# A change to a kernel

A Trainium2 kernel in raw Bass. Each change is traced through the code before it is run; then its result is given, and at the end why.

## The inputs

The reference program's inputs, by name, type and shape:

~~~text
x: float32 [2, 1024, 256]
ctx_1024: float32 [2, 77, 256]
mask_BxS2_ik0: int32 [2, 77]
g_xattn: float32 [1]
g_ffn: float32 [1]
L0_xattn_q_w: float32 [256, 256]
L0_xattn_q_b: float32 [256]
L0_xattn_k_w: float32 [256, 256]
L0_xattn_k_b: float32 [256]
L0_xattn_v_w: float32 [256, 256]
L0_xattn_v_b: float32 [256]
L0_ffn_gate_w: float32 [256, 8]
L0_ffn_w1: float32 [8, 256, 1024]
L0_ffn_w2: float32 [8, 1024, 256]
~~~

## The kernel

This version passes the check below. Parts that the changes do not touch are left out, as marked.

~~~python
from contextlib import ExitStack
import concourse.bass as bass
from concourse import mybir
F32 = mybir.dt.float32
F16 = mybir.dt.float16
BF16 = mybir.dt.bfloat16
I32 = mybir.dt.int32
ACT = mybir.ActivationFunctionType
ALU = mybir.AluOpType
AX = mybir.AxisListType
P = 128
MB = 128
EPS = 1e-5
WSCALE = 256.0
QSCALE = 16.0
MASKED = -1.0e30
UNROLL = 4
def at(t, n=1):
    return bass.ds(t, n)
def flamingo_moe_block(nc, x, ctxT, mask, g_xattn, g_ffn, wqT, q_b, wkT, k_b, wvT, v_b, gate_w, w1, w2, out):
    B, L, D = x.shape
    LK = mask.shape[1]
    H, HD = 16, D // 16
    E, _, F = w1.shape
    NT = B * L // P
    TB = L // P
    KD = D // P
    KF = F // P
    HG = P // HD
    NG = H // HG
    RG = 4
    PW = 2 * LK
    SW = 2 * PW
    HR = H // RG
    HK = H * LK
    NC = -(-HK // P)
    TAIL = HK - (NC - 1) * P
    VW = HD + 1
    CH = 3
    head0 = [min(P * c // LK, H - CH) for c in range(NC)]
    NP = B * L * 2 // (2 * MB)
    NU = 2 * NP + E - 1
    NJ = NP + E - 1
    units = [[2 * i, 2 * i + 1] if i < NP else [NP + i] for i in range(NJ)]
    first_unit = [u[0] for u in units] + [NU]
    first_step = [KF * MB // 512 * u for u in first_unit]
    sent = [MB // P * sum(len(units[n]) for n in range(i % 2, i + 1, 2)) * 16 for i in range(NJ)]
    RW = D + 1 + E
    TOK = slice(D, D + 1)
    WTS = slice(D + 1, RW)
    NS = 4
    CAP = B * L + MB
    DUMP = (E - 1) * CAP + B * L
    GT = UNROLL
    CONSTS = 11
    POOL_LOW = (1,)
    PIECE = 256
    WCH = 4 * E
    LG = SW
    xs = nc.dram_tensor("token_rows", [E * CAP, RW], I32).ap()
    with ExitStack() as ctx:
        def sb(name, shape, dt):
            return ctx.enter_context(nc.sbuf_tensor(name, shape, dt))
        def ps(name, shape, dt=F32):
            return ctx.enter_context(nc.psum_tensor(name, shape, dt))
        def sem(name):
            return ctx.enter_context(nc.semaphore(name))
        X = sb("X", [P, NT, D], F32)
        W = sb("W", [P, WCH + 2, 2, F], F16)
        Wf = W[:, :, :, :].rearrange("p n s f -> p (n s f)").bitcast(F32).rearrange("p (n f) -> p n f", f=F)
        We = W[:, 0:WCH, :, :].rearrange("p (e c) s f -> p e c s f", c=4)
        kbd = sb("kbd", [P, B, NG, 2, PW], F16)
        vbd = sb("vbd", [P, B, NC, CH * VW], F32)
        prob = sb("prob", [P, 2, HK], F32)
        probT = sb("probT", [P, NC * P], F32)
        rows = sb("rows", [P, 2 * GT, RW], F32)
        xn = sb("xn", [P, 2, D], F32)
        xnT = sb("xnT", [P, 2, 2, KD, P], F16)
        qT = sb("qT", [P, 2, 2, NG, P], F16)
        att = sb("att", [P, D], F32)
        xn2T = sb("xn2T", [P, 2, D], F32)
        wqs = sb("wqs", [P, 2, KD, D], F16)
        lent = {"probT": [probT[:, :], 0],
                "prob": [prob[:, :, :].rearrange("p a b -> p (a b)"), 0]}
        def setup_view(n, where="probT"):
            room, o = lent[where]
            lent[where][1] = o + n
            assert o + n <= room.shape[1]
            return room[:, o:o + n]
        wk = setup_view(KD * D, "prob").rearrange("p (k n) -> p k n", k=KD)
        wv = setup_view(KD * D, "prob").rearrange("p (k n) -> p k n", k=KD)
        cT = setup_view(KD * B * LK).rearrange("p (k n) -> p k n", k=KD)
        vaug = setup_view(B * H * VW).rearrange("p (b h w) -> p b h w", b=B, h=H)
        spread = setup_view(LK + P)
        maski = setup_view(B * LK).bitcast(I32).rearrange("p (b k) -> p b k", b=B)
        vb = setup_view(D, "prob")
        wq = setup_view(KD * D, "prob").rearrange("p (k n) -> p k n", k=KD)
        kTf = setup_view(NG * B * LK, "prob").rearrange("p (g n) -> p g n", g=NG)
        kTs = setup_view(NG * B * LK, "prob").bitcast(F16).rearrange("p (s g n) -> p s g n", s=2, g=NG)
# ... lines 100 to 119 left out
        yb = rows[:, 4:8, 0:D].rearrange("p (a h) d -> p a h d", a=2)
        gate = sb("gate", [P, KD, E], F32)
        ident = sb("ident", [P, P], F32)
        wscale = sb("wscale", [P, 1], F32)
        ident16 = sb("ident16", [P, P], F16)
        before = sb("before", [P, P], BF16)
# ... lines 126 to 135 left out
        iota_i = rows[:, :, :].rearrange("p a d -> p (a d)")[:, 0:2 * NU].bitcast(I32).rearrange("p (s j) -> p s j", s=2)
        stat1 = xn2T[:, :, :].rearrange("p a d -> p (a d)")[:, 0:NT * 6].rearrange("p (t s) -> p t s", t=NT)
        mv1 = sb("mv1", [P, NT, 2], F32)
        ve1 = sb("ve1", [P, NT], F32)
# ... lines 140 to 147 left out
        rstd2 = sb("rstd2", [P, 2, 1], F32)
        logit = sb("logit", [P, NT, E], F32)
        rt = {n: sb("rt_" + n, [P, GT, E], F32) for n in
              ("shift", "exp", "p", "eq", "c", "p2", "rank", "s1", "s2", "w1", "w2")}
# ... lines 152 to 177 left out
        pT = ps("pT", [P, 512])
        pS = ps("pS", [P, 4, 512])
        pP = ps("pP", [P, 2, 512])
        pO = ps("pO", [P, 512])
        pQ = pT[:, NG * P:2 * NG * P]
        pK = pS[:, 2, 0:NG * B * LK]
        pR = pS[:, 3, LG:LG + (GT + 1) * E]
        hbank = [pS[:, i, :] for i in range(4)]
        ybank = [pP[:, 0, :], pP[:, 1, :]]
        tbank = [pT[:, :], pO[:, :]]
        x_in = [sem(f"x_in{i}") for i in range(4)]
        wq_in = sem("wq_in")
        kv_in = sem("kv_in")
        small_in = sem("small_in")
        gate_in = sem("gate_in")
        mask_in = sem("mask_in")
        gains_in = sem("gains_in")
        const_made = sem("const_made")
        ident_made = sem("ident_made")
        chunk_made = sem("chunk_made")
# ... lines 198 to 225 left out
        s_ps = sem("s_ps")
        max_done = sem("max_done")
        shift_done = sem("shift_done")
        prob_ready = sem("prob_ready")
        pt_ps = sem("pt_ps")
        pt_sb = sem("pt_sb")
        o_ps = sem("o_ps")
        rsum_done = sem("rsum_done")
        att_done = sem("att_done")
# ... lines 235 to 243 left out
        xn2T_sb = sem("xn2T_sb")
        logit_ps = sem("logit_ps")
        logit_sb = sem("logit_sb")
# ... lines 247 to 276 left out
        x1_sent = sem("x1_sent")
        def some(count):
            return not isinstance(count, int) or count > 0
        def attention_steps(eng, step):
            for s in range(NT + 2 * UNROLL):
                step(s, s % UNROLL, s // UNROLL - 2 if s > 2 * UNROLL and s % UNROLL > 0 else None)
        def live(t):
            return not isinstance(t, int) or 0 <= t < NT
        def late(t):
            return isinstance(t, int) and t >= NT - GT
        def batch_of(eng, t):
            return t // TB if isinstance(t, int) else eng.snap(t // TB)
        block = ctx.enter_context(nc.Block())
        @block.sync
        def _(sp):
# ... lines 292 to 303 left out
            def load_expert(e):
                if some(e * 16):
                    sp.wait_ge(w_in[0], e * 16)
                sp.dma_start(Wf[:, at(e * 4 + 2, 2), :], w1r[:, at(e), :, :].rearrange("p o k f -> p (o k) f")
                             ).then_inc(w_in[0], 16)
                if some(e * 16):
                    sp.wait_ge(w_in[1], e * 16)
                sp.dma_start(Wf[:, at(e * 4 + 4, 2), :].rearrange("p c (f d) -> p c f d", d=D),
                             w2r[:, at(e), :, :, :].rearrange("p o c f d -> p (o c) f d")).then_inc(w_in[1], 16)
            load_expert(0)
            with sp.Fori(1, E) as e:
# ... lines 315 to 322 left out
            for e in range(E):
                sp.reg_load(r, padi[0:1, e:e + 1])
                sp.dma_start(xs[at(sp.snap(r, min_val=0, max_val=(E - 1) * CAP + B * L), MB), :], zrows.bitcast(I32)).then_inc(pads_sent, 16)
            sp.wait_ge(pads_sent, 16 * E)
            sp.wait_ge(blk_ready, 3)
            for k in range(GT):
                sp.wait_ge(rows_sent[k], 32 * (NT // GT))
            for i in range(NJ):
# ... lines 331 to 333 left out
                for h, n in enumerate(units[i]):
                    sp.reg_load(r, blk_r[0:1, n:n + 1])
                    sp.dma_start(xb[:, i % 2, h, :].bitcast(I32), xs[at(sp.snap(r, min_val=0, max_val=DUMP), MB), :]).then_inc(xb_in[i % 2], 16)
            sp.wait_ge(x1_sent, 16 * NT)
            for a in range(2):
                sp.wait_ge(y_out[a], sent[NJ - 1 if (NJ - 1) % 2 == a else NJ - 2])
        @block.gpsimd
        def _(pool):
            pool.memset(ident[:, :], 0.0).then_inc(const_made, 1)
            pool.memset(ident16[:, :], 0.0).then_inc(const_made, 1)
            pool.memset(neghalf[:, :], -0.5).then_inc(const_made, 1)
            pool.memset(ones[:, :], 1.0).then_inc(const_made, 1)
            pool.memset(wscale[:, :], WSCALE).then_inc(const_made, 1)
            pool.memset(before[:, :], 1.0).then_inc(const_made, 1)
            pool.memset(headm[:, :, :], 1.0).then_inc(const_made, 1)
            pool.memset(chunkm[:, :, :], 1.0).then_inc(const_made, 1)
            pool.memset(spread[0:LK, :], 0.0).then_inc(const_made, 1)
            pool.memset(vaug[0:LK, :, :, HD:VW], 1.0).then_inc(const_made, 1)
            pool.memset(count[:, :], 0.0).then_inc(const_made, 1)
            pool.wait_ge(const_made, CONSTS)
            for t in (ident, ident16):
                pool.affine_select(out=t[:, :], in_=t[:, :], compare_op=ALU.not_equal, fill=1.0, base=0,
# ... lines 356 to 388 left out
            def inverse_deviation(c):
                q = slice(c * NT // 4, (c + 1) * NT // 4)
                pool.wait_ge(mv1_done, (c + 1) * NT // 4)
                pool.tensor_scalar(ve1[:, q], mv1[:, q, 1], EPS, None, ALU.add).then_inc(ve1_done, 1)
                pool.wait_ge(ve1_done, c + 1)
                pool.tensor_tensor(rstd1[:, q], ve1[:, q], neghalf[:, q], ALU.pow).then_inc(rstd1_done, 1)
# ... lines 395 to 403 left out
            def stand_in_rows():
                pool.wait_ge(w_lo, WCH)
                pool.memset(zrows, 0.0).then_inc(zero_made, 1)
                pool.memset(upto[:, :, :], 1.0).then_inc(zero_made, 1)
                pool.wait_ge(zero_made, 2)
                pool.affine_select(out=upto[:, :, :], in_=upto[:, :, :], compare_op=ALU.is_ge, fill=0.0, base=0,
                                   pattern=[[1, E], [-1, E]], channel_multiplier=0).then_inc(zero_made, 1)
                pool.iota(zrows[:, TOK].bitcast(I32), pattern=[[0, 1]], base=B * L, channel_multiplier=1).then_inc(zero_made, 1)
                pool.wait_ge(zero_made, 4)
                pool.dma_start(xs[DUMP:DUMP + MB, :], zrows.bitcast(I32)).then_inc(dump_sent, 16)
                pool.dma_start(out[B * L:B * L + P, :], zrows[:, 0:D]).then_inc(dump_sent, 16)
            def scatter(k, g):
                for c in range(2):
                    pool.indirect_dma_start(
                        out=xs[:, :], out_offset=bass.IndirectOffsetOnAxis(ap=sloti[:, g % 2, c, k:k + 1], axis=0),
                        in_=rows[:, g % 2 * GT + k, :].bitcast(I32), in_offset=None).then_inc(rows_sent[k], 16)
            def step(s, u, grp):
# ... lines 421 to 434 left out
                if u == 0 and s >= 3 * GT:
                    pool.wait_ge(xn2_ready, min(s - GT, NT))
                    scatter(2, s // GT - 3)
                    scatter(3, s // GT - 3)
# ... lines 439 to 469 left out
        def _(act):
# ... lines 471 to 474 left out
            act.dma_start(maski[:, :, :], mask.rearrange("(o b) k -> o b k", o=1).broadcast_to([P, B, LK])).then_inc(mask_in, 16)
            act.dma_start(gate[:, :, :], gate_w.rearrange("(k p) e -> p k e", p=P)).then_inc(gate_in, 16)
            act.wait_ge(gains_in, 32)
            act.activation(gains[:, 2:4], gains[:, 0:2], ACT.Tanh).then_inc(tanh_done, 1)
# ... lines 479 to 489 left out
            def step(s, u, grp):
                def probabilities_out(t, r):
                    act.wait_ge(pt_ps, t * 3 + r + 1)
                    if r == 0:
                        if some(t):
                            act.wait_ge(o_ps, t)
                    lo_c, hi_c = 4 * r, min(4 * r + 4, NC)
                    full = hi_c if hi_c < NC else NC - 1
                    last = act.activation(probT[:, lo_c * P:full * P], pP[:, r % 2, 0:(full - lo_c) * P], ACT.Copy)
                    if hi_c == NC:
                        last = act.activation(probT[0:TAIL, full * P:NC * P],
                                              pP[0:TAIL, r % 2, (full - lo_c) * P:(NC - lo_c) * P], ACT.Copy)
                    last.then_inc(pt_sb, 1)
                def weight_high(c):
                    act.activation(W[:, at(s * 2 + c), 0, :].rearrange("p o f -> p (o f)"),
                                   Wf[:, at(s * 2 + c + 2), :].rearrange("p o f -> p (o f)"),
                                   ACT.Copy, scale=WSCALE).then_inc(w_hi, 1)
                if live(s - 3):
                    probabilities_out(s - 3, 0)
                    probabilities_out(s - 3, 1)
                t, a = s - 5, (u + 1) % 2
                if live(t):
                    act.wait_ge(xn2T_ps, t + 1)
                    if some(t - 1):
                        act.wait_ge(logit_ps, t - 1)
                    act.activation(xn2T[:, a, :], pT[:, 0:D], ACT.Copy).then_inc(xn2T_sb, 1)
                if live(s - 3):
                    probabilities_out(s - 3, 2)
                t, a = s, u % 2
                if live(t):
                    act.wait_ge(xnT_ps, t + 1)
                    if some(t - 1):
                        act.wait_ge(q_ps, t - 1)
                    act.activation(xnT[:, a, 0, :, :], pT[:, 0:KD * P].rearrange("p (k n) -> p k n", k=KD),
                                   ACT.Copy).then_inc(xnT_hi, 1)
                if live(s):
                    act.wait_ge(w_in[u % 2], s * 8 + 16 - u % 2 * 8)
                    if some(s * 2):
                        n = act.snap(s * 2)
                        act.wait_ge(const_made, CONSTS)
                        act.wait_ge(w_lo, n)
                    weight_high(1)
                    weight_high(0)
                if grp is not None and u == 1:
                    act.wait_ge(route_done, grp * 26 + 2)
                    act.activation(rt["exp"][:, :, :], rt["shift"][:, :, :], ACT.Exp).then_inc(exp_ready, 1)
                t, a = s - 2, u % 2
                if live(t):
                    act.wait_ge(shift_done, t * 2 + 2)
                    act.activation(prob[:, a, :], prob[:, a, :], ACT.Exp,
                                   scale=float(HD) ** -0.5 / QSCALE).then_inc(prob_ready, 1)
                t, a = s, u % 2
                if live(t):
                    act.wait_ge(q_ps, t + 1)
                    if some(t - 1):
                        act.wait_ge(s_ps, t - 1)
                    for g in range(NG):
                        act.activation(qT[:, a, 0, g, :], pQ[:, g * P:(g + 1) * P], ACT.Identity,
                                       bias=qb16[:, g:g + 1]).then_inc(q_hi, 1)
                if live(s):
                    n = act.snap(s * 2 + 2)
                    act.wait_ge(const_made, CONSTS)
                    act.wait_ge(w_hi, n)
                    for c in (1, 0) if u in POOL_LOW else (1,):
                        last = act.activation(Wf[:, at(s * 2 + c + 2), :].rearrange("p o f -> p (o f)"),
                                              Wf[:, at(s * 2 + c + 2), :].rearrange("p o f -> p (o f)"),
                                              ACT.Copy, scale=WSCALE)
                    last.then_inc(w_scaled, 1)
            attention_steps(act, step)
            def gelu(i):
                for n in range(first_step[i], first_step[i + 1]):
                    act.wait_ge(h_ps, n + 1)
                    if n + 1 > NS:
                        act.wait_ge(h_lo, n + 1 - NS)
                    act.activation(hid[:, n % NS, :], hbank[n % NS][:, 0:512], ACT.Gelu_apprx_tanh,
                                   scale=1.0 / WSCALE).then_inc(h_act, 1)
            def y_copy(i):
                act.wait_ge(h_used, first_step[i + 1])
                act.wait_ge(meta_done, 3 * (i + 1))
                if i > 1:
                    act.wait_ge(y_out[i % 2], sent[i - 2])
                for h, n in enumerate(units[i]):
                    act.activation(yb[:, i % 2, h, :], ybank[i % 2][:, h * D:(h + 1) * D], ACT.Copy,
                                   scale=blk_w[:, n:n + 1]).then_inc(y_sb, 1)
            def x_high(i):
                n = len(units[i]) * D
                act.wait_ge(xbT_ps, i + 1)
                if i > 1:
                    act.wait_ge(h_ps, first_step[i - 1])
                act.activation(xbT[:, i % 2, 0:n], tbank[i % 2][:, 0:n], ACT.Copy).then_inc(xbT_hi, 1)
# ... lines 580 to 589 left out
        def _(pe):
            pe.wait_ge(kv_in, 64)
            for g in range(NG):
                for k in range(KD):
                    mm = pe.matmul(pK[:, g * B * LK:(g + 1) * B * LK], wk[:, k, g * P:(g + 1) * P], cT[:, k, :],
                                   start=(k == 0), stop=(k == KD - 1))
            mm.then_inc(k_ps, 1)
            for b in range(B):
                for k in range(KD):
                    mm = pe.matmul(pS[0:LK, b, 0:D], cT[:, k, b * LK:(b + 1) * LK], wv[:, k, :],
                                   start=(k == 0), stop=(k == KD - 1))
            mm.then_inc(v_ps, 1)
            pe.wait_ge(vaug_done, B)
            pe.wait_ge(chunk_made, -(-(LK + P) // LK))
            pe.wait_ge(const_made, CONSTS)
            for c in range(NC):
                r0 = P * c % LK
                o = c % (NC // 2) * B * CH * VW
                mm = pe.matmul(pP[:, c // (NC // 2), o:o + B * CH * VW].rearrange("p (b n) -> p b n", b=B),
                               spread[0:LK, r0:r0 + P],
                               vaug[0:LK, :, head0[c]:head0[c] + CH, :].rearrange("p b h w -> p b (h w)"),
                               start=True, stop=True)
            mm.then_inc(vc_ps, 1)
            pe.wait_ge(ident_made, 2)
            pe.wait_ge(wq_lo, 1)
            pe.wait_ge(k_sb, NG)
            def step(s, u, grp):
                tp, ap = s - 3, (u + 1) % 2
                def probabilities(r):
                    if some(tp * 3 + max(r - 1, 0)):
                        pe.wait_ge(pt_sb, tp * 3 + max(r - 1, 0))
                    for c in range(4 * r, min(4 * r + 4, NC)):
                        n = P if c < NC - 1 else TAIL
                        mm = pe.transpose(pP[0:n, r % 2, (c - 4 * r) * P:(c - 4 * r + 1) * P],
                                          prob[:, ap, c * P:c * P + n], ident[:, :])
                    mm.then_inc(pt_ps, 1)
                def values(r):
                    pe.wait_ge(pt_sb, tp * 3 + r + 1)
                    for c in range(4 * r, min(4 * r + 4, NC)):
                        n = P if c < NC - 1 else TAIL
                        mm = pe.matmul(pO[:, head0[c] * VW:(head0[c] + CH) * VW], probT[0:n, c * P:(c + 1) * P],
                                       vbd[0:n, at(b), c, :].rearrange("p o n -> p (o n)"),
                                       start=(c == 0), stop=(c == NC - 1), skip_group_check=True)
                    return mm
                if live(tp):
                    b = batch_of(pe, tp)
                    if isinstance(tp, int) and tp == 0:
                        pe.wait_ge(vbd_done, 2 * B)
                    pe.wait_ge(prob_ready, tp + 1)
                    probabilities(0)
                    probabilities(1)
                t, r = s - 5, (s - 5) % (2 * GT)
                if live(t):
                    pe.wait_ge(xn2_ready, t + 1)
                    pe.wait_ge(xnT_lo, min(s, NT) if isinstance(s, int) else s)
                    if some(NG * min(s, NT) if isinstance(s, int) else NG * s):
                        pe.wait_ge(q_lo, NG * min(s, NT) if isinstance(s, int) else NG * s)
                    for k in range(KD):
                        mm = pe.transpose(pT[:, k * P:(k + 1) * P], rows[:, r, k * P:(k + 1) * P], ident[:, :])
                    mm.then_inc(xn2T_ps, 1)
                if live(tp):
                    if some(tp):
                        pe.wait_ge(att_done, tp)
                    values(0)
                    probabilities(2)
                t, a = s, u % 2
                if live(t):
                    pe.wait_ge(xn_ready, t + 1)
                    if some(t - 4):
                        pe.wait_ge(xn2T_sb, t - 4)
                    if some(t):
                        pe.wait_ge(xnT_lo, t)
                    if some(NG * t):
                        pe.wait_ge(q_lo, NG * t)
                    for k in range(KD):
                        mm = pe.transpose(pT[:, k * P:(k + 1) * P], xn[:, a, k * P:(k + 1) * P], ident[:, :])
                    mm.then_inc(xnT_ps, 1)
                if live(tp):
                    values(1)
                    values(2).then_inc(o_ps, 1)
                t, a = s, u % 2
                if live(t):
                    pe.wait_ge(xnT_lo, t + 1)
                    for g in range(NG):
                        for n, (ws, k, xp) in enumerate([(ws, k, xp) for k in range(KD)
                                                         for ws, xp in ((0, 0), (0, 1), (1, 0))]):
                            mm = pe.matmul(pQ[:, g * P:(g + 1) * P], wqs[:, ws, k, g * P:(g + 1) * P],
                                           xnT[:, a, xp, k, :], start=(n == 0), stop=(n == 3 * KD - 1))
                    mm.then_inc(q_ps, 1)
                if grp is not None and u == 2:
                    pe.wait_ge(pick_ready, grp + 1)
                    pe.wait_ge(shift_done, 2 * min(s - 1, NT) if isinstance(s, int) else (s - 1) * 2)
                    for k in range(GT + 1):
                        for m in range(min(k, GT)):
                            mm = pe.matmul(pR[:, k * E:(k + 1) * E], ones[:, :], pick16[:, m, :],
                                           start=(m == 0), stop=(k == GT and m == GT - 1))
                        if k < GT:
                            mm = pe.matmul(pR[:, k * E:(k + 1) * E], before[:, :], pick16[:, k, :],
                                           start=(k == 0), stop=True)
                    mm.then_inc(rank_ps, 1)
                t, a = s - 5, (u + 1) % 2
                if live(t):
                    pe.wait_ge(xn2T_sb, t + 1)
                    if isinstance(t, int) and t == 0:
                        pe.wait_ge(gate_in, 16)
                    pe.wait_ge(shift_done, 2 * min(s - 1, NT) if isinstance(s, int) else (s - 1) * 2)
                    if some(t):
                        pe.wait_ge(logit_sb, t)
                    for k in range(KD):
                        mm = pe.matmul(pS[:, 2, LG:LG + E], xn2T[:, a, k * P:(k + 1) * P], gate[:, k, :],
                                       start=(k == 0), stop=(k == KD - 1))
                    mm.then_inc(logit_ps, 1)
                t, a = s - 1, (u + 1) % 2
                if live(t):
                    b = batch_of(pe, t)
                    if isinstance(t, int) and t == 0:
                        pe.wait_ge(kbd_done, B * NG * 2)
                        pe.wait_ge(mask_done, 1)
                    pe.wait_ge(q_lo, NG * (t + 1))
                    if some(t * 2):
                        pe.wait_ge(shift_done, t * 2)
                    for r in range(RG):
                        pe.matmul(pS[:, r, 0:SW], ones[r * 32:r * 32 + 1, :],
                                  maskrow[r * 32:r * 32 + 1, at(b), :, :].rearrange("p b o k -> p (b o) k").broadcast_to([1, HR, LK]),
                                  start=True, stop=False)
                    for qs, ks in ((0, 0), (0, 1), (1, 0)):
                        for g in range(NG):
                            for r in range(RG):
                                mm = pe.matmul(pS[:, r, g * PW:(g + 1) * PW], qT[r * 32:(r + 1) * 32, a, qs, g, :],
                                               kbd[r * 32:(r + 1) * 32, at(b), g, ks, :].rearrange("p o n -> p (o n)"),
                                               start=False, stop=(qs == 1 and g == NG - 1))
                    mm.then_inc(s_ps, 1)
            attention_steps(pe, step)
            pe.wait_ge(blk_ready, 3)
            pe.wait_ge(w_lo, WCH)
            ereg = pe.alloc_register("block_expert")
            def load_x(i):
                w = len(units[i]) * P
                pe.wait_ge(xb_in[i % 2], sent[i])
                if i > 1:
                    pe.wait_ge(xbT_sb, i - 1)
                for h in range(len(units[i])):
                    for k in range(KD):
                        mm = pe.transpose(tbank[i % 2][:, k * w + h * P:k * w + (h + 1) * P],
                                          xb[:, i % 2, h, k * P:(k + 1) * P], ident[:, :])
                mm.then_inc(xbT_ps, 1)
            def expert_of(i):
                pe.reg_load(ereg, blk_e[0:1, i:i + 1])
                return pe.snap(ereg, min_val=0, max_val=E - 1)
            def up(i):
                w = len(units[i]) * P
                per = 512 // w
                e = expert_of(i)
                xT = xbT[:, i % 2, 0:2 * KD * w].rearrange("p (s k n) -> p s k n", s=2, k=KD)
                pe.wait_ge(xbT_sb, i + 1)
                for s in range(first_step[i], first_step[i + 1]):
                    if s + 1 > NS:
                        pe.wait_ge(h_act, s + 1 - NS)
                    for m in range(per):
                        f = (s - first_step[i]) * per + m
                        for n, (k, ws, xp) in enumerate([(k, ws, xp) for k in range(KD)
                                                         for ws, xp in ((0, 0), (0, 1), (1, 0))]):
                            mm = pe.matmul(hbank[s % NS][:, m * w:(m + 1) * w],
                                           We[:, at(e), k, ws, f * P:(f + 1) * P].rearrange("p o n -> p (o n)"),
                                           xT[:, xp, k, :], start=(n == 0), stop=(n == 3 * KD - 1))
                    mm.then_inc(h_ps, 1)
            def down(i):
                w = len(units[i]) * P
# ... lines 758 to 761 left out
                for s in range(first_step[i], first_step[i + 1]):
                    pe.wait_ge(h_lo, s + 1)
                    for m in range(per):
                        f = (s - first_step[i]) * per + m
                        for hp, ws in ((0, 0), (1, 0), (0, 1)):
                            for h in range(len(units[i])):
                                mm = pe.matmul(ybank[i % 2][:, h * D:(h + 1) * D],
                                               hidS[:, s % NS, hp, m * w + h * P:m * w + (h + 1) * P],
                                               We[:, at(e), 2 + f // (KF // 2), ws, f % (KF // 2) * D:(f % (KF // 2) + 1) * D
                                                  ].rearrange("p o n -> p (o n)"),
                                               start=(f + hp + ws + h == 0),
                                               stop=(f == KF - 1 and ws == 1 and h == len(units[i]) - 1),
                                               skip_group_check=True)
                    mm.then_inc(h_used, 1)
            load_x(0)
            load_x(1)
# ... lines 778 to 785 left out
        def _(dve):
            def statistics(c):
                dve.wait_ge(x_in[c], 16)
                for t in range(c * NT // 4, (c + 1) * NT // 4):
                    dve.bn_stats(stat1[:, t, :], X[:, t, :]).then_inc(stat1_done, 1)
                for t in range(c * NT // 4, (c + 1) * NT // 4):
                    dve.wait_ge(stat1_done, t + 1)
                    dve.bn_aggr(mv1[:, t, :], stat1[:, t, :]).then_inc(mv1_done, 1)
# ... lines 794 to 801 left out
            dve.wait_ge(v_ps, 1)
            dve.wait_ge(const_made, CONSTS)
            for b in range(B):
                dve.tensor_tensor(vaug[0:LK, b, :, 0:HD], pS[0:LK, b, 0:D].rearrange("p (h w) -> p h w", h=H),
                                  vb[0:LK, :].rearrange("p (h w) -> p h w", h=H), ALU.add).then_inc(vaug_done, 1)
            dve.wait_ge(tanh_done, 1)
# ... lines 808 to 810 left out
            SELECT = 20
            def wide(v):
                return v.rearrange("p (t o) -> p t o", o=1).broadcast_to([P, GT, E])
            def shift_logits(g, t0):
                dve.wait_ge(logit_sb, t0 + GT)
                lg = logit[:, at(t0, GT), :]
                dve.tensor_reduce(rv["max"][:, :], lg, AX.X, ALU.max).then_inc(route_done, 1)
                dve.wait_ge(route_done, g * 26 + 1)
                dve.tensor_tensor(rt["shift"][:, :, :], lg, wide(rv["max"][:, :]), ALU.subtract).then_inc(route_done, 1)
            def select_experts(g, t0):
                R, V = rt, rv
                base = g * 26
                n = 2
                def done(ins):
                    nonlocal n
                    n += 1
                    ins.then_inc(route_done, 1)
                def after():
                    dve.wait_ge(route_done, base + n)
                dsc = desc[:, :].rearrange("p (o e) -> p o e", o=1).broadcast_to([P, GT, E])
                oh1 = chosen[:, 0, at(t0, GT), :]
                oh2 = chosen[:, 1, at(t0, GT), :]
                dve.wait_ge(exp_ready, g + 1)
                done(dve.tensor_reduce(V["sum"][:, :], R["exp"][:, :, :], AX.X, ALU.add))
# ... lines 835 to 860 left out
                done(dve.tensor_tensor(oh2, dsc, wide(V["f2"][:, :]), ALU.is_equal))
                after()
                dve.tensor_tensor(pick16[:, :, :], oh1, oh2, ALU.add).then_inc(pick_ready, 1)
                done(dve.tensor_tensor(V["ws"][:, :], V["m1"][:, :], V["m2"][:, :], ALU.add))
                after()
                done(dve.reciprocal(V["rws"][:, :], V["ws"][:, :]))
                after()
                for c, m in enumerate(("m1", "m2")):
                    done(dve.scalar_tensor_tensor(out=comb[:, c, :], in0=V[m][:, :], scalar=gffn[:, 0:1],
                                                  in1=V["rws"][:, :], op0=ALU.mult, op1=ALU.mult))
                assert n == SELECT, n
                after()
                dve.tensor_tensor(R["w1"][:, :, :], oh1, wide(comb[:, 0, :]), ALU.mult).then_inc(share_done, 1)
                dve.tensor_tensor(R["w2"][:, :, :], oh2, wide(comb[:, 1, :]), ALU.mult).then_inc(share_done, 1)
            def give_slots(g, t0):
                R = rt
                base = g * 26
                n = SELECT
                oh1 = chosen[:, 0, at(t0, GT), :]
                oh2 = chosen[:, 1, at(t0, GT), :]
                def done(ins):
                    nonlocal n
                    n += 1
                    ins.then_inc(route_done, 1)
                def after():
                    dve.wait_ge(route_done, base + n)
                dve.wait_ge(rank_ps, g + 1)
                done(dve.tensor_tensor(R["rank"][:, :, :], pR[:, 0:GT * E].rearrange("p (t e) -> p t e", t=GT),
                                       count[:, :].rearrange("p (o e) -> p o e", o=1).broadcast_to([P, GT, E]), ALU.add))
                after()
                dve.tensor_tensor(count[:, :], pR[:, GT * E:(GT + 1) * E], count[:, :], ALU.add).then_inc(rank_used, 1)
                dve.wait_ge(rank_used, g + 1)
                done(dve.tensor_tensor(R["rank"][:, :, :], R["rank"][:, :, :],
                                       eoff[:, :].rearrange("p (o e) -> p o e", o=1).broadcast_to([P, GT, E]), ALU.add))
                after()
                done(dve.tensor_tensor(R["s1"][:, :, :], R["rank"][:, :, :], oh1, ALU.mult))
                done(dve.tensor_tensor(R["s2"][:, :, :], R["rank"][:, :, :], oh2, ALU.mult))
                after()
                done(dve.tensor_reduce(slot[:, 0, :], R["s1"][:, :, :], AX.X, ALU.add))
                done(dve.tensor_reduce(slot[:, 1, :], R["s2"][:, :, :], AX.X, ALU.add))
                rec = rows[:, g % 2 * GT:(g % 2 + 1) * GT, :]
                dve.wait_ge(share_done, g * 2 + 2)
                dve.wait_ge(tokens_made, 1)
                dve.tensor_copy(rec[:, :, TOK].bitcast(I32), tokens[:, at(t0, GT)].rearrange("p (t o) -> p t o", o=1)).then_inc(row_meta, 1)
                dve.tensor_tensor(rec[:, :, WTS], R["w1"][:, :, :], R["w2"][:, :, :], ALU.add).then_inc(row_meta, 1)
                after()
                dve.tensor_scalar(sloti[:, g % 2, :, :], slot[:, :, :], 0.0, None, ALU.add).then_inc(slots_ready, 1)
                assert n == 26, n
            def normalise(t, a):
                if some(t - 1):
                    dve.wait_ge(xnT_ps, t - 1)
                dve.tensor_scalar(xn[:, a, :], X[:, at(t), :].rearrange("p o d -> p (o d)"),
                                  mv1[:, at(t), 0], rstd1[:, at(t)], ALU.subtract,
                                  ALU.mult).then_inc(xn_ready, 1)
            def block_diagonal_keys():
                dve.wait_ge(kT_lo, 1)
                dve.wait_ge(pair_made, 1)
                for g in range(NG):
                    for h in range(2):
                        dve.tensor_tensor(
                            kbd[:, 0, g, h, :].rearrange("p (j k) -> p j k", j=2),
                            kTs[:, h, g, 0:LK].rearrange("p (o k) -> p o k", o=1).broadcast_to([P, 2, LK]),
                            pairm[:, :, :].broadcast_to([P, 2, LK]), ALU.mult).then_inc(kbd_done, 1)
                dve.wait_ge(mask_in, 16)
                dve.tensor_scalar(maskrow[:, :, 0, :], maski[:, :, :],
                                  0.0, MASKED, ALU.is_gt, ALU.mult).then_inc(mask_done, 1)
            def block_diagonal_values():
                dve.wait_ge(vc_ps, 1)
                dve.wait_ge(chunk_made, -(-(LK + P) // LK) + 2 * NC + 10)
                for b in range(B):
                    for n in range(2):
                        hc = NC // 2
                        src = pP[:, n, 0:hc * B * CH * VW].rearrange("p (c b h w) -> p b c h w", b=B, c=hc, h=CH)
                        dve.tensor_tensor(vbd[:, b, n * hc:(n + 1) * hc, :].rearrange("p c (h w) -> p c h w", h=CH),
                                          src[:, b, :, :, :],
                                          chunkm[:, n * hc:(n + 1) * hc, :].rearrange("p c (h o) -> p c h o", o=1).broadcast_to(
                                              [P, hc, CH, VW]), ALU.mult).then_inc(vbd_done, 1)
            def step(s, u, grp):
                if live(s) and u != 2:
                    dve.wait_ge(rstd1_done, 1 if isinstance(s, int) and s < NT // 4 else 4)
                    normalise(s, u % 2)
                t = s - 6
                if live(t):
                    dve.wait_ge(s_ps, min(s - 1, NT) if isinstance(s, int) else s - 1)
                    n = dve.snap(t + 1)
                    dve.wait_ge(const_made, CONSTS)
                    dve.wait_ge(logit_ps, n)
                    dve.tensor_copy(logit[:, at(t), :].rearrange("p o e -> p (o e)"), pS[:, 2, LG:LG + E]).then_inc(logit_sb, 1)
                if grp is not None and u == 3:
                    give_slots(grp, s - (2 * UNROLL + 3))
                if grp is not None and u == 1:
                    shift_logits(grp, s - (2 * UNROLL + 1))
                t, a = s - 2, u % 2
                if live(t):
                    dve.wait_ge(s_ps, t + 1)
                    scores = pS[:, :, 0:SW].rearrange("p r (h k) -> p r h k", h=HR)
                    shifted = prob[:, a, :].rearrange("p (r h k) -> p r h k", r=RG, h=HR)
                    peak = mx[:, a, :].rearrange("p (r h) -> p r h", r=RG)
                    dve.tensor_reduce(peak, scores, AX.X, ALU.max).then_inc(max_done, 2)
                    dve.wait_ge(max_done, t * 2 + 2)
                    if some(t * 3 - 3):
                        dve.wait_ge(pt_ps, t * 3 - 3)
                    def shift(r0):
                        dve.tensor_tensor(shifted[:, r0:r0 + 2, :, :], scores[:, r0:r0 + 2, :, :],
                                          peak[:, r0:r0 + 2, :].rearrange("p r (h o) -> p r h o", o=1).broadcast_to([P, 2, HR, LK]),
                                          ALU.subtract).then_inc(shift_done, 1)
                    shift(0)
                t, a = s, u % 2
                if live(t):
                    dve.wait_ge(xnT_hi, t + 1)
                    dve.tensor_tensor(xnT[:, a, 1, :, :], pT[:, 0:KD * P].rearrange("p (k n) -> p k n", k=KD),
                                      xnT[:, a, 0, :, :], ALU.subtract).then_inc(xnT_lo, 1)
                t, a = s - 2, u % 2
                if live(t):
                    shift(2)
                t, a, r = s - 4, u % 2, (s - 4) % (2 * GT)
                if live(t):
                    dve.wait_ge(rstd2_done, t + 1)
                    if t >= 2 * GT:
                        dve.wait_ge(xn2T_ps, t - 2 * GT + 1)
                        dve.wait_ge(rows_sent[t % GT], 32 * (t // GT - 1))
                    dve.tensor_scalar(rows[:, r, 0:D], X[:, at(t), :].rearrange("p o d -> p (o d)"), mv2[:, a, 0:1],
                                      rstd2[:, a, :], ALU.subtract, ALU.mult).then_inc(xn2_ready, 1)
                t, a = s - 3, (u + 1) % 2
                if live(t):
                    dve.wait_ge(o_ps, t + 1)
                    heads = pO[:, 0:H * VW].rearrange("p (h w) -> p h w", h=H)
                    dve.reciprocal(rsum[:, a, :], heads[:, :, HD]).then_inc(rsum_done, 1)
                    dve.wait_ge(rsum_done, t + 1)
                    dve.tensor_tensor(att[:, :].rearrange("p (h w) -> p h w", h=H), heads[:, :, 0:HD],
                                      rsum[:, a, :].rearrange("p (h o) -> p h o", o=1).broadcast_to([P, H, HD]),
                                      ALU.mult).then_inc(att_done, 1)
                    dve.wait_ge(att_done, t + 1)
                    dve.wait_ge(xn_ready, t + 1)
                    xt = X[:, at(t), :].rearrange("p o d -> p (o d)")
                    dve.scalar_tensor_tensor(out=xt, in0=att[:, :], scalar=gains[:, 2:3], in1=xt,
                                             op0=ALU.mult, op1=ALU.add).then_inc(x1_done, 1)
                    n = dve.snap(t + 1)
                    dve.wait_ge(const_made, CONSTS)
                    dve.wait_ge(x1_done, n)
                    dve.bn_stats(stat2[:, a, :], xt).then_inc(stat2_done, 1)
                    n = dve.snap(t + 1)
                    dve.wait_ge(const_made, CONSTS)
                    dve.wait_ge(stat2_done, n)
                    dve.bn_aggr(mv2[:, a, :], stat2[:, a, :]).then_inc(mv2_done, 1)
                t = s
                if live(t) and u not in POOL_LOW:
                    dve.wait_ge(w_hi, t * 2 + 2)
                    dve.scalar_tensor_tensor(out=W[:, at(t * 2), 1, :].rearrange("p o f -> p (o f)"),
                                             in0=Wf[:, at(t * 2 + 2), :].rearrange("p o f -> p (o f)"), scalar=WSCALE,
                                             in1=W[:, at(t * 2), 0, :].rearrange("p o f -> p (o f)"),
                                             op0=ALU.mult, op1=ALU.subtract).then_inc(w_lo, 1)
                if isinstance(s, int) and s == 0:
                    block_diagonal_keys()
                t, a = s, u % 2
                if live(t):
                    dve.wait_ge(q_hi, NG * (t + 1))
                    for g in range(NG):
                        dve.scalar_tensor_tensor(out=qT[:, a, 1, g, :], in0=pQ[:, g * P:(g + 1) * P],
                                                 scalar=qb16[:, g:g + 1], in1=qT[:, a, 0, g, :],
                                                 op0=ALU.add, op1=ALU.subtract).then_inc(q_lo, 1)
                if live(s) and u == 1:
                    normalise(s + 1, (u + 1) % 2)
                if isinstance(s, int) and s == 1:
                    block_diagonal_values()
                    for c in range(1, 4):
                        statistics(c)
                if grp is not None and u == 1:
                    select_experts(grp, s - (2 * UNROLL + 1))
            attention_steps(dve, step)
            nfin = 1
            def fin(ins, n=1):
                nonlocal nfin
                nfin += n
                ins.then_inc(final_done, 1)
                dve.wait_ge(final_done, nfin)
            def blkdone(ins):
                ins.then_inc(blk_ready, 1)
# ... lines 1039 to 1053 left out
            def by_unit(v, n):
                return v.rearrange("p (j o) -> p j o", o=1).broadcast_to([v.shape[0], n, E])
            def by_expert(v, n):
                return v.rearrange("p (o e) -> p o e", o=1).broadcast_to([v.shape[0], n, E])
# ... lines 1058 to 1081 left out
            def xb_copy(i):
                c = len(units[i])
                n, w = first_unit[i], c * P
                dve.wait_ge(xbT_hi, i + 1)
                dve.tensor_tensor(xbT[:, i % 2, KD * w:2 * KD * w], tbank[i % 2][:, 0:KD * w], xbT[:, i % 2, 0:KD * w],
                                  ALU.subtract).then_inc(xbT_sb, 1)
                rec = xb[:, i % 2, 0:c, :]
                dve.tensor_copy(blk_tok[:, n:n + c].rearrange("p (h o) -> p h o", o=1), rec[:, :, TOK].bitcast(I32)).then_inc(meta_done, 1)
                dve.tensor_tensor(weighed[:, n:n + c, :], rec[:, :, WTS], owner[:, n:n + c, :], ALU.mult).then_inc(meta_done, 1)
                dve.wait_ge(meta_done, 3 * i + 2)
                dve.tensor_reduce(blk_w[:, n:n + c], weighed[:, n:n + c, :], AX.X, ALU.add).then_inc(meta_done, 1)
            def split(i):
                for s in range(first_step[i], first_step[i + 1]):
                    dve.wait_ge(h_act, s + 1)
                    if s + 1 > NS:
                        dve.wait_ge(h_used, s + 1 - NS)
                    n = s % NS
                    dve.tensor_copy(hidS[:, n, 0, :], hid[:, n, :]).then_inc(h_hi, 1)
                    dve.wait_ge(h_hi, s + 1)
                    dve.tensor_tensor(hidS[:, n, 1, :], hid[:, n, :], hidS[:, n, 0, :], ALU.subtract).then_inc(h_lo, 1)
            xb_copy(0)
            xb_copy(1)
            for i in range(NJ):
                if i > 0 and i + 1 < NJ:
                    xb_copy(i + 1)
                split(i)
def kernel(**inputs):
# ... lines 1109 to 1111 left out
    def laid(a):
        return np.ascontiguousarray(a)
# ... lines 1114 to 1132 left out
    args = [nc.dram_tensor("in_" + n, a.shape, mybir.dt.from_np(a.dtype), kind="ExternalInput").ap()
            for n, a in given.items()]
    out = nc.dram_tensor("out_0", [given["x"][..., 0].size + P, given["x"].shape[-1]], F32, kind="ExternalOutput").ap()
# ... lines 1136 to 1139 left out
~~~

## The check

Each version is built for the chip and then run in the instruction-level simulator with its race detector on. The run must end, and the outputs must be finite and agree with the reference within bounds. A version can fail by a data race, a semaphore race, a deadlock, NaN or inf, wrong values, a read of memory that it has not written, or a refusal by the build. The simulator fills memory that was never written with NaN and refuses most reads of bytes that still belong to an earlier tile.

## Change 1, to the kernel above

~~~diff
--- before.py
+++ after.py
@@ -57,6 +57,7 @@
     PIECE = 256
     WCH = 4 * E
     LG = SW
+    LO = H * VW
     xs = nc.dram_tensor("token_rows", [E * CAP, RW], I32).ap()
     with ExitStack() as ctx:
         def sb(name, shape, dt):
@@ -648,9 +649,6 @@
                         mm = pe.transpose(pT[:, k * P:(k + 1) * P], rows[:, r, k * P:(k + 1) * P], ident[:, :])
                     mm.then_inc(xn2T_ps, 1)
                 if live(tp):
-                    if some(tp):
-                        pe.wait_ge(att_done, tp)
-                    values(0)
                     probabilities(2)
                 t, a = s, u % 2
                 if live(t):
@@ -665,7 +663,24 @@
                         mm = pe.transpose(pT[:, k * P:(k + 1) * P], xn[:, a, k * P:(k + 1) * P], ident[:, :])
                     mm.then_inc(xnT_ps, 1)
                 if live(tp):
+                    if some(tp):
+                        pe.wait_ge(att_done, tp)
+                    if some(s - 5):
+                        pe.wait_ge(logit_sb, s - 5)
+                    values(0)
                     values(1)
+                t, a = s - 5, (u + 1) % 2
+                if live(t):
+                    pe.wait_ge(xn2T_sb, t + 1)
+                    if t == 0:
+                        pe.wait_ge(gate_in, 16)
+                    if some(t):
+                        pe.wait_ge(logit_sb, t)
+                    for k in range(KD):
+                        mm = pe.matmul(pO[:, LO:LO + E], xn2T[:, a, k * P:(k + 1) * P], gate[:, k, :],
+                                       start=(k == 0 and not live(tp)), stop=(k == KD - 1), skip_group_check=True)
+                    mm.then_inc(logit_ps, 1)
+                if live(tp):
                     values(2).then_inc(o_ps, 1)
                 t, a = s, u % 2
                 if live(t):
@@ -687,18 +702,6 @@
                             mm = pe.matmul(pR[:, k * E:(k + 1) * E], before[:, :], pick16[:, k, :],
                                            start=(k == 0), stop=True)
                     mm.then_inc(rank_ps, 1)
-                t, a = s - 5, (u + 1) % 2
-                if live(t):
-                    pe.wait_ge(xn2T_sb, t + 1)
-                    if isinstance(t, int) and t == 0:
-                        pe.wait_ge(gate_in, 16)
-                    pe.wait_ge(shift_done, 2 * min(s - 1, NT) if isinstance(s, int) else (s - 1) * 2)
-                    if some(t):
-                        pe.wait_ge(logit_sb, t)
-                    for k in range(KD):
-                        mm = pe.matmul(pS[:, 2, LG:LG + E], xn2T[:, a, k * P:(k + 1) * P], gate[:, k, :],
-                                       start=(k == 0), stop=(k == KD - 1))
-                    mm.then_inc(logit_ps, 1)
                 t, a = s - 1, (u + 1) % 2
                 if live(t):
                     b = batch_of(pe, t)
@@ -885,6 +888,7 @@
                 def after():
                     dve.wait_ge(route_done, base + n)
                 dve.wait_ge(rank_ps, g + 1)
+                dve.wait_ge(s_ps, min(t0 + 2 * UNROLL + 2, NT))
                 done(dve.tensor_tensor(R["rank"][:, :, :], pR[:, 0:GT * E].rearrange("p (t e) -> p t e", t=GT),
                                        count[:, :].rearrange("p (o e) -> p o e", o=1).broadcast_to([P, GT, E]), ALU.add))
                 after()
@@ -939,13 +943,6 @@
                 if live(s) and u != 2:
                     dve.wait_ge(rstd1_done, 1 if isinstance(s, int) and s < NT // 4 else 4)
                     normalise(s, u % 2)
-                t = s - 6
-                if live(t):
-                    dve.wait_ge(s_ps, min(s - 1, NT) if isinstance(s, int) else s - 1)
-                    n = dve.snap(t + 1)
-                    dve.wait_ge(const_made, CONSTS)
-                    dve.wait_ge(logit_ps, n)
-                    dve.tensor_copy(logit[:, at(t), :].rearrange("p o e -> p (o e)"), pS[:, 2, LG:LG + E]).then_inc(logit_sb, 1)
                 if grp is not None and u == 3:
                     give_slots(grp, s - (2 * UNROLL + 3))
                 if grp is not None and u == 1:
@@ -1003,6 +1000,10 @@
                     dve.wait_ge(const_made, CONSTS)
                     dve.wait_ge(stat2_done, n)
                     dve.bn_aggr(mv2[:, a, :], stat2[:, a, :]).then_inc(mv2_done, 1)
+                t = s - 5
+                if live(t):
+                    dve.wait_ge(logit_ps, t + 1)
+                    dve.tensor_copy(logit[:, t, :], pO[:, LO:LO + E]).then_inc(logit_sb, 1)
                 t = s
                 if live(t) and u not in POOL_LOW:
                     dve.wait_ge(w_hi, t * 2 + 2)
~~~

### Trace

1. Hunks in order.
 - A new name `LO = H * VW`, a column offset in the `pO` bank.
 - PE `step`: `values(0)` and its `att_done` wait leave the spot before `probabilities(2)`.
 - PE `step`: after the `xn` transposes come the `att_done` wait, a new `logit_sb` wait at `s - 5`, `values(0)`, `values(1)`, the logit matmuls into `pO[:, LO:LO + E]`, then `values(2)`.
 - PE `step`: the old logit matmuls into `pS[:, 2, LG:LG + E]` go, with waits on `xn2T_sb`, `gate_in`, `shift_done` and `logit_sb`.
 - DVE `give_slots`: a new wait on `s_ps`.
 - DVE `step`: the old logit copy at `t = s - 6` goes, with waits on `s_ps`, `const_made` and `logit_ps`.
 - DVE `step`: a new copy at `t = s - 5` from `pO`, after `bn_aggr`.

2. Do the new columns fit? `pQ = pT[:, NG * P:2 * NG * P]` inside 512 columns gives D = NG*128 ≤ 256. With D = 256, HD = 16, VW = 17 and LO = 272. The last head group ends at (13+3)*17 = 272, because `head0` is capped at `H - CH`. The logits start exactly there. `pR` takes 5*E columns after SW in one bank, so E is small and 272+E stays under 512. One bank, no overlap.

3. Does the logit sum start from stale bits? `start=(k == 0 and not live(tp))` is False on normal steps. At s = 5, tp = 2: `values(0)` issues c = 0 with `start=True` on 128 output partitions. The Trainium skill's PSUM page says such a matmul clears the bits of the whole 2 KiB bank in the quadrants written, and a matmul without the flag overwrites where the bit is clear. Values matmuls set bits only below column 272. So k = 0 overwrites and k = 1 adds. Then `values(2)` continues without start and its partial sums keep their bits. The logit `stop` in mid-group has no effect on bits by the same page, and `skip_group_check=True` is given.

4. What of the tail? At s = NT+3, tp = NT is dead and t = NT-2, so k = 0 carries start and clears. The same holds at NT+4. No head group is open then, since `values(2)` of tp = NT-1 ended in step NT+2. Could DVE still be reading that last head sum? PE waits `logit_sb` ≥ NT-2, met by the copy of t = NT-3 in DVE step NT+2. That copy follows a DVE wait on `att_done` ≥ NT in the same step. Ordered.

5. Can `values(0)` at step s hit a DVE read of `pO`? Reads before it are heads up to tile s-4 (`att_done` ≥ s-3, the value of tp) and logits up to s-6 (`logit_sb` ≥ s-5). At s = 3 neither is needed. At s = 6: `att_done` ≥ 3 and `logit_sb` ≥ 1. Both reads of step 5 are covered. At s = NT+2: `logit_sb` ≥ NT-3, the copy of NT-4 from step NT+1. Exact.

6. Does the DVE logit copy run beside `values(2)`, which writes the same bank later than `logit_ps`? In step s the copy stands behind `dve.wait_ge(o_ps, t + 1)` with t = s-3, and `values(2).then_inc(o_ps, 1)` is PE's last write to `pO` in that step. The next PE write waits as in step 5. At NT+3 there are no values, so `logit_ps` ≥ NT-1 alone is enough. PE's write at NT+4 waits `logit_sb` ≥ NT-1. No collision in this bank.

7. Does moving `values(0)` past `probabilities(2)` break `pP` or `probT`? `probabilities(2)` writes `pP[:, 0]`, guarded by `pt_sb` ≥ tp*3+1, the ACT copy of r = 0. `values(0)` still waits for the same count. ACT overwrites `probT` for the next tile only after `o_ps` ≥ t, which follows all three values calls. Both hold.

8. Is a cycle made? Take s = 6.
 - PE: `probabilities(0)` and `(1)`, xn2T transposes (`xn2_ready` ≥ 2, DVE step 5), `probabilities(2)`, xn transposes (`xn2T_sb` ≥ 2), `att_done` ≥ 3, `logit_sb` ≥ 1, values, logits.
 - ACT: probability copies 0 and 1, xn2T copy (`xn2T_ps` ≥ 2, `logit_ps` ≥ 0), copy 2 on `pt_ps` ≥ 12, which PE issues before any wait on DVE step 6.
 - DVE step 5 supplies `att_done` = 3 and `logit_sb` = 1. Its `logit_ps` ≥ 1 comes from PE step 5, before the `o_ps` it already awaited.
 At u = 2 `normalise(s)` was done in the preceding step. All edges point to earlier work.

9. xn2T slot reuse: ACT at tile t waits `logit_ps` ≥ t-1, so logits of t-2 are finished with slot a. The PE read waits `xn2T_sb` ≥ t+1. `gate_in` is awaited at t = 0. `s` comes from a Python `range`, so `t == 0` and `logit[:, t, :]` are plain; both copy operands are [P, E].

10. `shift_logits` at s = 9 waits `logit_sb` ≥ t0+4 = 4. The copy now runs later inside a step, but for a tile one newer: step 8 copied tile 3. Count 4 is there. For s = NT+5 it needs NT, and step NT+4 copied NT-1. Matches.

11. The removed DVE `s_ps` wait also protected the `pR` read in bank 3, since PE writes scores of s-2 there after the rank matmuls of step s-1. The new wait is `min(t0 + 2 * UNROLL + 2, NT)`; with t0 = s-11 this is s-1. At s = 11: `s_ps` ≥ 10, scores of tile 9, PE step 10. PE step 10 needs `shift_done` ≥ 18, given in DVE step 10. At s = NT+3: `s_ps` ≥ NT, already final. Scores of PE step s wait `shift_done` ≥ 2(s-1), raised by DVE after `give_slots`. Closed both ways.

12. The removed PE `shift_done` wait guarded bank 2 for the old logits. Scores keep `pe.wait_ge(shift_done, t * 2)` and the rank block keeps its own wait. No remaining PE write to `pS` lost a guard. `const_made` is awaited on DVE before `attention_steps`.

13. After attention `pO` becomes `tbank[1]`. `load_x(1)` comes after `pe.wait_ge(blk_ready, 3)`. The `blkdone` calls that raise it lie in omitted DVE lines; DVE's last attention work is awaited through `logit_sb` by `shift_logits`. Parts of the Pool `step` are also omitted, and no printed line there uses the moved data.

14. Weighing: no fault stands on the printed lines. The riskiest new access is the unflagged logit matmul inside the open head group of `pO`. It is closed by `start=(c == 0)` in `values(0)` with the `logit_sb` wait ahead of it, and the DVE side by the `o_ps` wait. The forecast is a pass, with small doubt over the omitted lines.

Verdict before the run: it passes the check (chance of passing: 89 in 100).

### Result

The version passed the check. It also gave the right result on a Trainium2 chip.

## Why change 1 passed

A near version failed with a data race:

~~~text
PsumBankConflict: PSUM bank conflict (core 0): PE WRITE(pO) and the earlier DVE READ(pO) both use PSUM bank 7, partitions 0-31, and nothing orders them: the earlier instruction is DVE instruction #329 and engine PE is only synchronized with DVE instructions through #325.
Prior Instruction I-13336 : DVE TensorCopy wait:S[logit_ps]>=12 out=[dt.float32@logit_set+88:[[128, 128], [1, 8]]] in=[dt.float32@pO_set+272:[[512, 128], [1, 8]]]  update:S[logit_sb]++1
[cut]
~~~

From that version to this one:

~~~diff
--- before.py
+++ after.py
@@ -666,4 +666,6 @@
                     if some(tp):
                         pe.wait_ge(att_done, tp)
+                    if some(s - 5):
+                        pe.wait_ge(logit_sb, s - 5)
                     values(0)
                     values(1)
~~~

The easiest place to break is the bank of `pO`: PE now writes it for head sums and logits, and DVE reads both in a step (the head sums with two instructions, the logits with one). The near version lacked `pe.wait_ge(logit_sb, s - 5)` before `values(0)`.

Its message names the DVE copy with `logit_ps`>=12, output offset 88 = 11*8, input offset 272 = `LO`: tile 11, DVE step 16. `logit` is 128 wide with E = 8, so NT = 16. The PE instruction is not named; it is likely `values(0)` of step 17. There `att_done` >= 14 is met by tile 13, which DVE finishes in step 16 before that copy.

Through step 16 another wait hides the gap. `q_lo` >= NG * min(s, NT), before the xn2T transposes, covers DVE's `q_lo` work of step s-1, issued after the copy. At s = 17 the count stays at NG*16, from DVE step 15. The added wait asks for 12 there, which only tile 11's copy supplies, and 13 at s = 18.

Deciding rule, from the message and the Trainium skill's PSUM page: two engines on one bank and quadrant need ordering, even at disjoint columns. Inside a step, `o_ps` holds DVE back until `values(2)` ends. Sums stay right because `start=(c == 0)` clears the bank's bits before the unflagged logit matmul.

The trace in hindsight. The forecast was right. Step 5 decided it: `att_done` and `logit_sb` together cover both DVE reads of `pO` before `values(0)`, and the near version fails exactly without the second. Step 6 closes the other direction through `o_ps`. The trace did not see that `q_lo` already orders steps up to 16, so that the new wait matters at 17 and 18. Step 13 rested on left-out lines (`blkdone`, parts of the Pool step); the simulator pass and the correct chip result settle that doubt for this run.

To carry over. When a matmul result moves into a PSUM bank that another engine already reads, check that the next write to that bank waits for the last read of every tenant. Check the drain steps separately, where waits clamped by `min(s, NT)` stop advancing.
